# A change to a kernel

A Trainium2 kernel in Tile. Each change is traced through the code before it is run; then its result is given, and at the end why.

## The inputs

From the reference program:

~~~python
kernel_name = 'mk_flamingo_gated_d1_seqx_r4_1268f4'
~~~

The reference program's inputs, by name, type and shape:

~~~text
x: float32 [32, 112, 256]
ctx_1024: float32 [32, 375, 256]
g_xattn: float32 [1]
g_ffn: float32 [1]
L0_xattn_ln_m_g: float32 [256]
L0_xattn_ln_m_b: float32 [256]
L0_xattn_ln_l_g: float32 [256]
L0_xattn_ln_l_b: float32 [256]
L0_xattn_Wq: float32 [256, 1024]
L0_xattn_Wkv: float32 [256, 2048]
L0_xattn_Wout: float32 [1024, 256]
L0_ffn_gate_w: float32 [256, 8]
L0_ffn_w1: float32 [8, 256, 1024]
L0_ffn_b1: float32 [8, 1024]
L0_ffn_w2: float32 [8, 1024, 256]
L0_ffn_b2: float32 [8, 256]
~~~

## The kernel

This version passes the check below.

~~~python
from contextlib import ExitStack
import concourse.bass as bass
import concourse.tile as tile
from concourse import mybir
from concourse.masks import make_identity
from concourse._compat import with_exitstack
F32 = mybir.dt.float32
I32 = mybir.dt.int32
AF = mybir.ActivationFunctionType
ALU = mybir.AluOpType
AX = mybir.AxisListType
ET = mybir.EngineType
PSUM = bass.MemoryType.PSUM
EPS = 1e-5
HEADS = 16
DH = 64
BIG = 3.0e38
@with_exitstack
def kernel_body(
    ctx: ExitStack,
    tc: tile.TileContext,
    x: bass.AP,
    lat_ctx: bass.AP,
    g_xattn: bass.AP,
    g_ffn: bass.AP,
    ln_m_g: bass.AP,
    ln_m_b: bass.AP,
    ln_l_g: bass.AP,
    ln_l_b: bass.AP,
    wq: bass.AP,
    wkv: bass.AP,
    wout: bass.AP,
    gate_w: bass.AP,
    w1: bass.AP,
    b1: bass.AP,
    w2: bass.AP,
    b2: bass.AP,
    out: bass.AP,
):
    nc = tc.nc
    P = 128
    B, S, D = x.shape
    SC = lat_ctx.shape[1]
    INNER = wq.shape[1]
    E, _, FF = w1.shape
    KD = D // P
    NF = FF // P
    NP = HEADS // 2
    CC = 3
    CP = SC // CC
    NK = SC + S
    T = B * S
    CAP = T
    PADS = E * CAP
    NSLOT = 2 * T // P + E - 1
    NE = 6
    NB = 3
    SURE = NSLOT - 3
    AHEAD = 4
    C = D + 4
    TS = T // P
    SB = P // 16
    assert S == P - P // SB and B % SB == 0
    groups = [4] * 6 + [2, 2]
    begin = [sum(groups[:g]) for g in range(len(groups))]
    group = [(g, j) for g, n in enumerate(groups) for j in range(n)]
    chunks = [(c * CP, CP) for c in range(CC)] + [(SC, S)]
    NCK = 4
    KC = (NK + NCK - 1) // NCK
    NKP = NCK * KC
    keys = [(c * KC, min(KC, NK - c * KC)) for c in range(NCK)]
    def ended(b):
        return (SB - 1) * (b // SB) + b % SB - 1 if b % SB else None
    NG = NP // 2
    outf = out.rearrange("b s d -> (b s) d")
    xf = x.rearrange("b s d -> (b s) d")
    const = ctx.enter_context(tc.tile_pool(name="const", bufs=1))
    dram = ctx.enter_context(tc.tile_pool(name="dram", bufs=1, space=bass.MemoryType.DRAM))
    xg = dram.tile([E * CAP + P, C], F32, name="xg")
    b1d = dram.tile([E, P, NF], F32, name="b1d")
    gwd = dram.tile([E, D], F32, name="gwd")
    ident = const.tile([P, P], F32, name="ident")
    make_identity(nc, ident)
    nhalf = const.tile([P, 4], F32, name="nhalf")
    nc.gpsimd.memset(nhalf, -0.5)
    rank = const.tile([P, E], F32, name="rank")
    for e in range(E):
        nc.gpsimd.memset(rank[:, e : e + 1], float(E - e))
    eoff = const.tile([P, E], F32, name="eoff")
    for e in range(E):
        nc.gpsimd.memset(eoff[:, e : e + 1], float(e * CAP))
    ones = const.tile([P, P], F32, name="ones")
    nc.gpsimd.memset(ones, 1.0)
    before = const.tile([P, P], F32, name="before")
    nc.gpsimd.memset(before, 1.0)
    nc.gpsimd.affine_select(
        out=before,
        in_=before,
        pattern=[[1, P]],
        compare_op=ALU.is_gt,
        fill=0.0,
        base=0,
        channel_multiplier=-1,
    )
    tok = const.tile([P, TS], I32, name="tok")
    nc.gpsimd.iota(tok, pattern=[[P, TS]], base=0, channel_multiplier=1)
    pad = const.tile([P, C], F32, name="pad")
    nc.gpsimd.memset(pad, 0.0)
    nc.gpsimd.iota(
        pad[:, D + 1 : D + 2].bitcast(I32), pattern=[[0, 1]], base=0, channel_multiplier=1
    )
    tokf = const.tile([P, 2], F32, name="tokf")
    nc.vector.tensor_copy(tokf, tok[:, :2])
    slot = const.tile([P, P], F32, name="slot")
    nc.gpsimd.iota(
        slot, pattern=[[1, P]], base=0, channel_multiplier=0, allow_small_or_imprecise_dtypes=True
    )
    row = const.tile([P, 1], F32, name="row")
    nc.gpsimd.iota(
        row, pattern=[[0, 1]], base=0, channel_multiplier=P, allow_small_or_imprecise_dtypes=True
    )
    sums = {
        tag: [const.tile([P, E + 4], F32, name=f"sums{tag}_{n}") for n in range(4)] for tag in "ab"
    }
    for tag in "ab":
        for n in range(4):
            nc.gpsimd.memset(sums[tag][n], 0.0)
    lg = const.tile([P, TS, E], F32, name="lg")
    macc = const.tile([P, E], F32, name="macc")
    nc.gpsimd.memset(macc, 0.0)
    tg = const.tile([P, 3], F32, name="tg")
    gw_sb = const.tile([P, E, D], F32, name="gw_sb")
    lnT = const.tile([P, 4 * KD], F32, name="lnT")
    b1T = const.tile([P, E * NF], F32, name="b1T")
    def fill(n):
        q = CAP // P
        rows = xg[n * CAP : (n + 1) * CAP, :].rearrange("(q p) c -> p q c", p=P)
        nc.sync.dma_start(rows, pad.unsqueeze(1).to_broadcast([P, q, C]))
    if True:
        at = ctx
        mp = at.enter_context(tc.tile_pool(name="map", bufs=1))
        wp = at.enter_context(tc.tile_pool(name="wattn", bufs=1))
        small = at.enter_context(tc.tile_pool(name="small", bufs=3))
        proj = at.enter_context(tc.tile_pool(name="proj", bufs=2))
        rows = at.enter_context(tc.tile_pool(name="rows", bufs=2))
        rt = at.enter_context(tc.tile_pool(name="rt", bufs=2))
        soft = at.enter_context(tc.tile_pool(name="soft", bufs=2))
        ps_m = at.enter_context(tc.tile_pool(name="ps_m", bufs=4, space=PSUM))
        ps_s = at.enter_context(tc.tile_pool(name="ps_s", bufs=2, space=PSUM))
        ends, soon = ExitStack(), ExitStack()
        kvp = ends.enter_context(tc.tile_pool(name="kvp", bufs=2))
        qk = ends.enter_context(tc.tile_pool(name="qk", bufs=2))
        wkvp = ends.enter_context(tc.tile_pool(name="wkvp", bufs=1))
        io = soon.enter_context(tc.tile_pool(name="io", bufs=3, side="right"))
        wqp = soon.enter_context(tc.tile_pool(name="wqp", bufs=1, side="right"))
        lnrows = wqp.tile([4 * KD, P], F32, name="lnrows")
        b1rows = wqp.tile([E * NF, P], F32, name="b1rows")
        wq_sb = wqp.tile([P, KD, INNER], F32, name="wq_sb")
        half = INNER // 2
        w11, w12, w22, s1, s2, s3, s4 = (
            wkvp.tile([P, 2, half], F32, name=f"wkv_{n}")
            for n in ("11", "12", "22", "s1", "s2", "s3", "s4")
        )
        wo_sb = wp.tile([P, NP, D], F32, name="wo_sb")
        xin, cin = {}, {}
        kvT, tT, qT, kT, vv = {}, {}, {}, {}, {}
        outT, lat = {}, {}
        def load(b):
            xin[b] = io.tile([S, 1, D], F32, tag="xin", name=f"xin_{b}", bufs=4)
            nc.sync.dma_start(xin[b][:, 0, :], x[b])
            cin[b] = io.tile([CP, CC, D], F32, tag="cin", name=f"cin_{b}")
            rows = lat_ctx[b].rearrange("(p c) d -> p c d", c=CC)
            for lo, hi in ((0, S), (S, CP)):
                nc.sync.dma_start(cin[b][lo:hi], rows[lo:hi])
        def stat(st, mv, c, src):
            nc.vector.bn_stats(st[:, c, :], src)
            nc.vector.bn_aggr(mv[:, c, :], st[:, c, :])
        def ln_parts(b):
            st = small.tile([CP, CC + 1, 6], F32, tag="stc", name=f"stc_{b}")
            mv = small.tile([CP, CC + 1, 2], F32, tag="mvc", name=f"mvc_{b}")
            rs = small.tile([CP, CC + 1], F32, tag="rsc", name=f"rsc_{b}")
            def latents():
                stat(st[:S], mv[:S], CC, xin[b][:, 0, :])
                gp = nc.gpsimd
                ve = small.tile([CP, CC + 1], F32, tag="vec", name=f"vec_{b}")
                gp.tensor_scalar(ve[:, :CC], mv[:, :CC, 1], EPS, None, ALU.add)
                gp.tensor_tensor(rs[:, :CC], ve[:, :CC], nhalf[:CP, :CC], ALU.pow)
                v, e = mv[:S, CC, 1:2], ve[:S, CC:]
                gp.tensor_scalar(e, v, 1.0 + EPS, EPS * EPS, ALU.mult, ALU.add)
                gp.tensor_tensor(rs[:S, CC:], e, nhalf[:S, :1], ALU.pow)
            def apply(dst, src, rows, c, r):
                nc.vector.tensor_scalar(
                    dst, src, mv[:rows, c, 0:1], rs[:rows, r : r + 1], ALU.subtract, ALU.mult
                )
            def latents_apply():
                lat[b] = io.tile([S, 1, D], F32, tag="lat", name=f"lat_{b}", bufs=2)
                apply(lat[b][:, 0, :], xin[b][:, 0, :], S, CC, CC)
            first = [lambda c=c: stat(st, mv, c, cin[b][:, c, :]) for c in range(CC)]
            then = [
                lambda c=c: apply(cin[b][:, c, :], cin[b][:, c, :], CP, c, c) for c in range(CC)
            ]
            return first + [latents], then + [latents_apply]
        def turn(b, k, eng=None):
            if b % 2 == 0 and k == 0:
                kvT[b // 2] = kvp.tile([P, KD, 2, NKP], F32, tag="kvT", name=f"kvT_{b}")
                nc.gpsimd.memset(kvT[b // 2][:, :, :, NK:], 0.0)
            ps = ps_m.tile([P, 512], F32, tag="m", name=f"ps_turn_{b}_{k}")
            for c, (o, n) in enumerate(chunks):
                src = cin[b][:, c, :] if c < CC else lat[b][:, 0, :]
                nc.tensor.transpose(
                    ps[:, o : o + n], src[:, k * P : (k + 1) * P], ident[:n, :n]
                )
            dst = kvT[b // 2][:, k, b % 2, :]
            for lo, hi, v in ((0, SC, 0), (SC, NK, 2)):
                bias = lnT[:, (v + 1) * KD + k : (v + 1) * KD + k + 1]
                scale = lnT[:, v * KD + k : v * KD + k + 1]
                if eng is None:
                    nc.scalar.activation(
                        dst[:, lo:hi], ps[:, lo:hi], AF.Identity, bias=bias, scale=scale
                    )
                else:
                    eng.tensor_scalar(dst[:, lo:hi], ps[:, lo:hi], scale, bias, ALU.mult, ALU.add)
        def q_unit(g, i):
            qT[g, i] = qk.tile([P, 2, S], F32, tag="qT", name=f"qT_{g}_{i}", bufs=6)
            ps = ps_m.tile([P, 2, S], F32, tag="m", name=f"ps_q_{g}_{i}")
            for k in range(KD):
                nc.tensor.matmul(
                    ps,
                    lhsT=wq_sb[:, k, i * P : (i + 1) * P],
                    rhs=kvT[g][:, k, :, SC:NK],
                    start=(k == 0),
                    stop=(k == KD - 1),
                )
            nc.scalar.mul(qT[g, i], ps, DH**-0.5)
        def weight_sums(kv, i):
            a, b, d, e, f, g, h = (w[:, kv, i * P : (i + 1) * P] for w in (w11, w12, w22, s1, s2, s3, s4))
            nc.gpsimd.tensor_tensor(e, g, d, ALU.add)
            nc.gpsimd.tensor_tensor(f, e, a, ALU.subtract)
            nc.gpsimd.tensor_tensor(h, b, f, ALU.subtract)
            nc.gpsimd.tensor_tensor(g, a, g, ALU.subtract)
        def input_sums(g):
            (a0, b0), (a1, b1) = ([kvT[g][:, k, u, :] for u in range(2)] for k in range(KD))
            tT[g] = kvp.tile([P, 4, NKP], F32, tag="tT", name=f"tT_{g}")
            t1, t2, t3, t4 = (tT[g][:, n, :] for n in range(4))
            return [
                lambda o=o, l=l, r=r: nc.gpsimd.tensor_tensor(o, l, r, ALU.subtract)
                for o, l, r in ((t1, b0, a0), (t2, b1, t1), (t3, b1, b0), (t4, a1, t2))
            ]
        def k_plain(b, i):
            ps = ps_m.tile([P, 512], F32, tag="m", name=f"ps_k_{b}_{i}")
            for k, w in enumerate(((w11, w12), (s3, w22))[i // NG]):
                c = (i % NG) * P
                nc.tensor.matmul(
                    ps[:, :NK],
                    lhsT=w[:, 0, c : c + P],
                    rhs=kvT[b // 2][:, k, b % 2, :NK],
                    start=(k == 0),
                    stop=(k == KD - 1),
                )
            kT[b, i] = qk.tile([P, NK], F32, tag="kT", name=f"kT_{b}_{i}", bufs=6)
            nc.scalar.copy(kT[b, i], ps[:, :NK])
        def seven(kv, j):
            g, i = divmod(j, NG)
            a, b = 2 * g, 2 * g + 1
            (a0, _), (a1, b1) = ([kvT[g][:, k, u, :] for u in range(2)] for k in range(KD))
            t1, t2, t3, t4 = (tT[g][:, n, :] for n in range(4))
            v = {}
            def new(at, n):
                if kv == 0:
                    if n is None:
                        v[at] = qk.tile([P, NK], F32, tag="tmpk", name=f"tmpk_{j}", bufs=1)
                    else:
                        v[at] = kT[n] = qk.tile(
                            [P, NK], F32, tag="kT", name=f"kT_{n[0]}_{n[1]}", bufs=6
                        )
                elif n is None:
                    v[at] = qk.tile([KC, NCK, P], F32, tag="tmpv", name=f"tmpv_{j}", bufs=1)
                else:
                    v[at] = vv[j][:, :, n[0] - a, n[1] // NG, :]
            def product(n, w, x):
                if kv == 0:
                    ps = ps_m.tile([P, 512], F32, tag="m", name=f"ps_k_{j}_{n}")[:, :NK]
                    nc.tensor.matmul(
                        ps, lhsT=w[:, 0, i * P : (i + 1) * P], rhs=x[:, :NK], start=True, stop=True
                    )
                else:
                    ps = ps_m.tile([KC, NCK, P], F32, tag="m", name=f"ps_v_{j}_{n}")
                    for c in range(NCK):
                        nc.tensor.matmul(
                            ps[:, c, :],
                            lhsT=x[:, c * KC : (c + 1) * KC],
                            rhs=w[:, 1, i * P : (i + 1) * P],
                            start=True,
                            stop=True,
                        )
                return ps
            def add(o, l, r):
                nc.gpsimd.tensor_tensor(v[o], v[l], v[r], ALU.add)
            def p1():
                if kv == 1:
                    vv[j] = proj.tile([KC, NCK, 2, 2, P], F32, tag="vv", name=f"vv_{j}")
                new("11", (a, i))
                nc.scalar.copy(v["11"], product(1, w11, a0))
            def p6():
                new("t", None)
                nc.scalar.copy(v["t"], product(6, s2, t2))
                add("t", "11", "t")
            def p7():
                new("21", (a, i + NG))
                nc.scalar.copy(v["21"], product(7, s3, t3))
                add("21", "t", "21")
            def p5():
                new("22", (b, i + NG))
                nc.scalar.copy(v["22"], product(5, s1, t1))
                new("12", (b, i))
                add("12", "t", "22")
                add("22", "21", "22")
            def last(at, n, w, x):
                nc.vector.tensor_tensor(v[at], product(n, w, x), v[at], ALU.add)
            return (
                [p1, p6, p7, p5],
                [
                    lambda: last("11", 2, w12, a1),
                    lambda: last("21", 4, w22, t4),
                    lambda: last("12", 3, s4, b1),
                ],
            )
        pss, nmx, ex, sm, exT = {}, {}, {}, {}, {}
        def heads_of(n):
            g, m = divmod(n, 2 * NG)
            return 2 * g + m % 2, (m // 2, m // 2 + NG)
        def scores(n):
            b, pairs = heads_of(n)
            for i in pairs:
                ps = ps_s.tile([S, 2, 512], F32, tag="s", name=f"ps_s_{b}_{i}")
                for j in range(2):
                    r = slice(j * DH, (j + 1) * DH)
                    nc.tensor.matmul(
                        ps[:, j, :NK],
                        lhsT=qT[b // 2, i][r, b % 2, :],
                        rhs=kT[b, i][r, :],
                        start=True,
                        stop=True,
                    )
                pss[b, i] = ps
            for i in pairs:
                nmx[b, i] = soft.tile([S, 2], F32, tag="nmx", name=f"nmx_{b}_{i}", bufs=4)
                nc.vector.tensor_reduce(
                    nmx[b, i], pss[b, i][:, :, :NK], AX.X, ALU.max, negate=True
                )
        def exps(n, p):
            b, i = heads_of(n)[0], heads_of(n)[1][p]
            ps = pss.pop((b, i))
            t = soft.tile([S, 2, NKP], F32, tag="ex", name=f"ex_{b}_{i}", bufs=4)
            nc.gpsimd.memset(t[:, :, NK:], 0.0)
            sm[b, i] = soft.tile([S, 2], F32, tag="sm", name=f"sm_{b}_{i}", bufs=4)
            for j in range(2):
                nc.scalar.activation(
                    t[:, j, :NK],
                    ps[:, j, :NK],
                    AF.Exp,
                    bias=nmx[b, i][:, j : j + 1],
                    accum_out=sm[b, i][:, j : j + 1],
                )
            ex[b, i] = t
        def norm(n, p):
            b, i = heads_of(n)[0], heads_of(n)[1][p]
            rc = soft.tile([S, 2], F32, tag="rc", name=f"rc_{b}_{i}", bufs=4)
            nc.vector.reciprocal(rc, sm.pop((b, i)))
            for j in range(2):
                nc.vector.tensor_scalar_mul(
                    ex[b, i][:, j, :NK], ex[b, i][:, j, :NK], rc[:, j : j + 1]
                )
        def turn_attn(n, h):
            b, i, j = heads_of(n)[0], heads_of(n)[1][h // 2], h % 2
            ps = ps_m.tile([KC, NCK, S], F32, tag="m", name=f"ps_t_{b}_{i}_{j}")
            for c in range(NCK):
                nc.tensor.transpose(
                    ps[:, c, :], ex[b, i][:, j, c * KC : (c + 1) * KC], ident[:S, :S]
                )
            exT[b, i, j] = soft.tile([KC, NCK, S], F32, tag="exT", name=f"exT_{b}_{i}_{j}", bufs=9)
            nc.vector.tensor_copy(exT[b, i, j], ps)
        def attend(j):
            g, i = divmod(j, NG)
            ps = ps_m.tile([P, 2, 2 * S], F32, tag="m", name=f"ps_o_{j}")
            for r in range(2):
                for x in range(2):
                    for c, (_, m) in enumerate(keys):
                        for y in range(2):
                            nc.tensor.matmul(
                                ps[y * DH : (y + 1) * DH, r, x * S : (x + 1) * S],
                                lhsT=vv[j][:m, c, x, r, y * DH : (y + 1) * DH],
                                rhs=exT[2 * g + x, i + r * NG, y][:m, c, :],
                                start=(c == 0),
                                stop=(c == NCK - 1),
                            )
            t, end = 2 * g * S, 2 * (g + 1) * S
            while t < end:
                slab, at = divmod(t, P)
                n = min(P - at, end - t)
                if slab not in outT:
                    outT[slab] = soft.tile([P, NP, P], F32, tag="outT", name=f"outT_{slab}", bufs=3)
                o = t - 2 * g * S
                nc.scalar.copy(outT[slab][:, i::NG, at : at + n], ps[:, :, o : o + n])
                t += n
        xr, sel, topv = {}, {}, {}
        ps_p, rsx, mvx, x1 = {}, {}, {}, {}
        def load_slab(i):
            x1[i] = rows.tile([P, D], F32, tag="x1", name=f"x1_{i}")
            nc.sync.dma_start(x1[i], xf[i * P : (i + 1) * P, :])
        def project(i):
            g, j = group[i]
            if j == 0:
                xr[g] = rows.tile([P, groups[g], 2, C], F32, tag="xr", name=f"xr_{g}")
                nc.gpsimd.memset(xr[g][:, :, :, D + 2 :], 0.0)
            ps_p[i] = ps_m.tile([P, D], F32, tag="m", name=f"ps_p_{i}")
            heads = outT.pop(i)
            for c in range(NP):
                nc.tensor.matmul(
                    ps_p[i],
                    lhsT=heads[:, c, :],
                    rhs=wo_sb[:, c, :],
                    start=(c == 0),
                    stop=(c == NP - 1),
                )
        def residual(i):
            nc.vector.scalar_tensor_tensor(
                x1[i], ps_p.pop(i), tg[:, 0:1], x1[i], ALU.mult, ALU.add
            )
            nc.sync.dma_start(outf[i * P : (i + 1) * P, :], x1[i])
            st = small.tile([P, 1, 6], F32, tag="stx", name=f"stx_{i}")
            mvx[i] = small.tile([P, 1, 2], F32, tag="mvx", name=f"mvx_{i}")
            stat(st, mvx[i], 0, x1[i])
            ve = small.tile([P, 1], F32, tag="vex", name=f"vex_{i}")
            nc.gpsimd.tensor_scalar(ve, mvx[i][:, 0, 1:2], EPS, None, ALU.add)
            rsx[i] = small.tile([P, 1], F32, tag="rsx", name=f"rsx_{i}")
            nc.gpsimd.tensor_tensor(rsx[i], ve, nhalf[:, :1], ALU.pow)
        def normed(i):
            g, j = group[i]
            nc.vector.tensor_scalar(
                xr[g][:, j, 0, :D], x1[i], mvx[i][:, 0, 0:1], rsx[i], ALU.subtract, ALU.mult
            )
            nc.gpsimd.tensor_copy(xr[g][:, j, 1, :D], xr[g][:, j, 0, :D])
        def logits_of(i, lo, hi):
            g, j = group[i]
            for e in range(lo, hi):
                junk = rt.tile([P, D], F32, tag="junk", name=f"junk_{i}_{e}", bufs=1)
                nc.vector.tensor_tensor_reduce(
                    junk,
                    xr[g][:, j, 0, :D],
                    gw_sb[:, e, :],
                    1.0,
                    0.0,
                    ALU.mult,
                    ALU.add,
                    lg[:, i, e : e + 1],
                )
        def over_e(v):
            return v.unsqueeze(2).to_broadcast([P, v.shape[1], E])
        def over_b(v, n):
            return v.unsqueeze(1).to_broadcast([P, n, E])
        def first_largest(src, n, g):
            mx = rt.tile([P, src.shape[1]], F32, tag=f"mx{n}", name=f"mx{n}_{g}")
            nc.vector.tensor_reduce(mx, src, AX.X, ALU.max)
            at = rt.tile([P, src.shape[1], E], F32, tag=f"sel{n}", name=f"sel{n}_{g}")
            nc.vector.tensor_tensor(at, src, over_e(mx), ALU.is_equal)
            nc.vector.tensor_tensor(at, at, over_b(rank, src.shape[1]), ALU.mult)
            top = rt.tile([P, src.shape[1]], F32, tag=f"top{n}", name=f"top{n}_{g}")
            nc.vector.tensor_reduce(top, at, AX.X, ALU.max)
            nc.vector.tensor_tensor(at, at, over_e(top), ALU.is_equal)
            return mx, at
        outgoing = []
        def route_parts(g):
            RG, b0 = groups[g], begin[g]
            logits = lg[:, b0 : b0 + RG, :]
            v = {}
            def new(tag, shape, dtype=F32):
                v[tag] = rt.tile(shape, dtype, tag=tag, name=f"{tag}_{g}")
                return v[tag]
            def first_choice():
                v["m1"], v["s1"] = first_largest(logits, 1, g)
            def second_choice():
                rest = new("rest", [P, RG, E])
                nc.vector.scalar_tensor_tensor(rest, v["s1"], -BIG, logits, ALU.mult, ALU.add)
                v["m2"], v["s2"] = first_largest(rest, 2, g)
                th = new("th", [P, RG])
                nc.vector.tensor_tensor(th, v["m1"], v["m2"], ALU.subtract)
            def counts():
                both = new("both", [P, RG, E])
                nc.vector.tensor_tensor(both, v["s1"], v["s2"], ALU.add)
                had = new("had", [P, RG, E])
                nc.vector.tensor_copy(had[:, 0, :], macc)
                for j in range(1, RG):
                    nc.vector.tensor_tensor(
                        had[:, j, :], had[:, j - 1, :], both[:, j - 1, :], ALU.add
                    )
                nc.vector.tensor_tensor(macc, had[:, RG - 1, :], both[:, RG - 1, :], ALU.add)
            def places():
                ps = ps_m.tile([P, RG, E], F32, tag="m", name=f"ps_pos_{g}")
                v["ps"] = ps
                nc.tensor.matmul(
                    ps, lhsT=before, rhs=v["both"], start=True, stop=False
                )
                nc.tensor.matmul(ps, lhsT=ones, rhs=v["had"], start=False, stop=True)
            def tanh():
                nc.scalar.activation(v["th"], v["th"], AF.Tanh, scale=0.5)
            def gates():
                half = new("half", [P, RG])
                nc.vector.tensor_scalar(half, v["th"], tg[:, 2:3], None, ALU.mult)
                nc.vector.tensor_scalar(xr[g][:, :, 0, D], half, tg[:, 2:3], None, ALU.add)
                nc.vector.tensor_scalar(
                    xr[g][:, :, 1, D], half, -1.0, tg[:, 2:3], ALU.mult, ALU.add
                )
                for k in range(2):
                    nc.gpsimd.tensor_copy(
                        xr[g][:, :, k, D + 1].bitcast(I32), tok[:, b0 : b0 + RG]
                    )
            def slots_of():
                place = new("place", [P, RG, E])
                nc.vector.tensor_tensor(place, v["ps"], over_b(eoff, RG), ALU.add)
                slot = new("slot", [P, 2, RG])
                for k, s in enumerate((v["s1"], v["s2"])):
                    nc.vector.tensor_tensor(s, s, place, ALU.mult)
                    nc.vector.tensor_reduce(slot[:, k, :], s, AX.X, ALU.add)
                sloti = new("sloti", [P, 2, RG], I32)
                nc.vector.tensor_copy(sloti, slot)
                for j in range(RG):
                    for k in range(2):
                        outgoing.append(
                            lambda j=j, k=k: nc.gpsimd.indirect_dma_start(
                                out=xg[:, :],
                                out_offset=bass.IndirectOffsetOnAxis(
                                    ap=sloti[:, k, j : j + 1], axis=0
                                ),
                                in_=xr[g][:, j, k, :],
                                in_offset=None,
                            )
                        )
            def strangers():
                far = new("far", [P, 2, E])
                nc.vector.tensor_tensor(
                    far, tokf.unsqueeze(2).to_broadcast([P, 2, E]), v["ps"][:, :2, :], ALU.subtract
                )
                nc.vector.scalar_tensor_tensor(
                    far, v["both"][:, :2, :], float(T), far, ALU.mult, ALU.add
                )
            def stranger_hits(j, e):
                v["hit"] = rt.tile([P, 2, P], F32, tag="hit", name=f"hit_{j}_{e}", bufs=1)
                nc.vector.tensor_tensor(
                    v["hit"],
                    slot.unsqueeze(1).to_broadcast([P, 2, P]),
                    v["far"][:, j, e : e + 2].unsqueeze(2).to_broadcast([P, 2, P]),
                    ALU.is_equal,
                )
            def stranger_ids(j, e):
                if j == 0 and e == 0:
                    new("one", [P, E])
                ps = ps_m.tile([P, 2], F32, tag="m", name=f"ps_ids_{j}_{e}")
                for n in range(2):
                    nc.tensor.matmul(
                        ps[:, n : n + 1],
                        lhsT=v["hit"][:, n, :],
                        rhs=tokf[:, j : j + 1],
                        start=True,
                        stop=True,
                    )
                at = v["one"][:, e : e + 2]
                if j == 0:
                    nc.vector.tensor_copy(at, ps)
                else:
                    nc.vector.tensor_tensor(at, ps, at, ALU.add)
            def strangers_out():
                idi = new("idi", [P, E], I32)
                nc.vector.tensor_copy(idi, v["one"])
                nc.sync.dma_start(
                    xg[:PADS, D + 1 : D + 2].rearrange("(e p) o -> p e o", p=CAP)[:P].bitcast(I32),
                    idi.unsqueeze(2),
                )
            pads = strangers, stranger_hits, stranger_ids, strangers_out
            if g == 0:
                return first_choice, second_choice, tanh, counts, places, gates, slots_of, pads
            return first_choice, second_choice, tanh, counts, places, gates, slots_of
        def counted():
            ps = ps_m.tile([P, E], F32, tag="m", name=f"ps_count_{nc.next_id()}")
            nc.tensor.matmul(ps, lhsT=ones, rhs=macc, start=True, stop=True)
            return ps
        def whole_blocks(tag, rows_, less, up):
            whole = mp.tile([P, E], I32, name=f"whole{tag}")
            if less is None:
                nc.vector.tensor_scalar(whole, rows_, up, None, ALU.add)
            else:
                nc.vector.scalar_tensor_tensor(whole, rows_, up, less, ALU.add, ALU.subtract)
            nc.vector.tensor_single_scalar(whole, whole, -P, op=ALU.bitwise_and)
            size = sums[tag][0]
            nc.vector.tensor_copy(size[:, 4:], whole)
            for n in range(3):
                src, dst = sums[tag][n : n + 2]
                nc.vector.tensor_tensor(
                    dst[:, 4:], src[:, 4:], src[:, 4 - (1 << n) : E + 4 - (1 << n)], ALU.add
                )
            return size[:, 4:], sums[tag][3][:, 3:]
        def located(tag, first, start, last):
            begun = mp.tile([P, E], F32, name=f"begun{tag}")
            where = mp.tile([P, 4], F32, name=f"where{tag}")
            one = mp.tile([P, 1], F32, name=f"one{tag}")
            nc.vector.tensor_scalar(begun, first[:, :E], row, None, ALU.is_le)
            nc.vector.tensor_reduce(where[:, 0:1], begun, AX.X, ALU.add)
            nc.vector.tensor_tensor(
                begun[:, : E - 1], begun[:, : E - 1], begun[:, 1:], ALU.subtract
            )
            step = mp.tile([P, E], F32, name=f"step{tag}")
            nc.vector.tensor_tensor(step, start, first[:, :E], ALU.subtract)
            nc.vector.tensor_tensor(step, step, begun, ALU.mult)
            nc.vector.tensor_reduce(one, step, AX.X, ALU.add)
            nc.vector.tensor_tensor(where[:, 1:2], one, row, ALU.add)
            yield
            nc.vector.tensor_scalar(one, row, float(-NB * P), None, ALU.add)
            nc.vector.tensor_scalar(begun, first[:, :E], one, None, ALU.is_le)
            nc.vector.tensor_reduce(one, begun, AX.X, ALU.add)
            if last is not None:
                nc.vector.tensor_tensor(one, one, last, ALU.add)
            nc.vector.tensor_tensor(where[:, 2:3], one, where[:, 0:1], ALU.not_equal)
            nc.vector.tensor_scalar(where[:, 0:1], where[:, 0:1], -1.0, None, ALU.add)
            nc.vector.memset(where[:, 3:4], 1.0)
            if last is not None:
                nc.vector.tensor_tensor(one, row, first[:, E : E + 1], ALU.is_lt)
                nc.vector.tensor_copy(where[:, 3:4], one)
                r = where[:, 1:2]
                nc.vector.tensor_scalar(r, r, float(-PADS), None, ALU.add)
                nc.vector.tensor_scalar(r, r, one, float(PADS), ALU.mult, ALU.add)
            wherei = mp.tile([P, 4], I32, name=f"wherei{tag}")
            nc.vector.tensor_copy(wherei, where)
            found["ab".index(tag)] = wherei
        found = {}
        def locate_early():
            full, first = whole_blocks("a", found.pop("ps"), None, 0.0)
            taken = mp.tile([P, E], F32, name="taken")
            nc.vector.tensor_scalar(
                taken, first[:, :E], -1.0, float(NE * P), ALU.mult, ALU.add
            )
            nc.vector.tensor_scalar(taken, taken, 0.0, None, ALU.max)
            nc.vector.tensor_tensor(taken, taken, full, ALU.min)
            found["taken"] = taken
            found["start"] = mp.tile([P, E], F32, name="start")
            nc.vector.tensor_tensor(found["start"], taken, eoff, ALU.add)
            yield
            yield from located("a", first, eoff, None)
            yield
            last = found["last"] = mp.tile([P, 1], F32, name="last")
            begun = mp.tile([P, E], F32, name="begunl")
            nc.vector.tensor_scalar(last, row, float((NE - NB) * P), None, ALU.add)
            nc.vector.tensor_scalar(begun, first[:, :E], last, None, ALU.is_le)
            nc.vector.tensor_reduce(last, begun, AX.X, ALU.add)
            nc.vector.tensor_scalar(begun[:, :1], row, float(NB * P), None, ALU.is_lt)
            nc.vector.tensor_tensor(last, last, begun[:, :1], ALU.mult)
            yield
        def locate_late():
            _, first = whole_blocks("b", found.pop("ps"), found["taken"], float(P - 1))
            for _ in located("b", first, found["start"], found["last"]):
                pass
        weights_of = []
        def weight_buffers(pool, n):
            weights_of.append(
                (
                    pool.tile([P, KD, FF], F32, name=f"w1_{n}"),
                    pool.tile([P, NF], F32, name=f"b1_{n}"),
                    pool.tile([P, NF, D], F32, name=f"w2_{n}"),
                    pool.tile([P, D], F32, name=f"b2_{n}"),
                )
            )
        xs, xsT, hid, psy, ys = {}, {}, {}, {}, {}
        def number(t, n, most, engines=(ET.SP,)):
            late, i = (0, t) if t < NE else (1, t - NE)
            return nc.values_load(
                found[late][i : i + 1, n : n + 1],
                engines=list(engines),
                min_val=0,
                max_val=most,
                skip_runtime_bounds_check_because="made above from counts that add up to 2 * T",
            )
        def fetch_rows(t):
            r = number(t, 1, PADS)
            i, new = (t - NE) % (AHEAD + 1 + NE), AHEAD + 1
            if t < NE or i >= new:
                xs[t] = found["early"].tile([P, C], F32, tag="xs", name=f"xs_{t}", bufs=NE)
            else:
                xs[t] = found["rows"].tile([P, C], F32, tag="xs", name=f"xs_{t}", bufs=new)
            nc.sync.dma_start(xs[t], xg[bass.ds(r, P), :])
        def fetch_weights(t):
            e = number(t, 0, E - 1)
            new = {"cond": number(t, 2, 1)} if t >= NB else {}
            w1t, b1t, w2t, b2t = weights_of[t % NB]
            for dst, src in (
                (w1t, w1[bass.ds(e, 1)].rearrange("o (k p) f -> p (o k) f", p=P)),
                (b1t, b1d[bass.ds(e, 1)].rearrange("o p c -> p (o c)")),
                (w2t, w2[bass.ds(e, 1)].rearrange("o (c p) d -> p (o c) d", p=P)),
                (b2t, b2[bass.ds(e, 1), :].to_broadcast([P, D])),
            ):
                nc.sync.dma_start(dst, src, **new)
        def turn_rows(t, copy=None):
            ps = ps_m.tile([P, KD, P], F32, tag="m", name=f"ps_x_{t}")
            for k in range(KD):
                nc.tensor.transpose(ps[:, k, :], xs[t][:, k * P : (k + 1) * P], ident)
            xsT[t] = found["tiles"].tile([P, KD, P], F32, tag="xsT", name=f"xsT_{t}")
            (copy or nc.vector.tensor_copy)(xsT[t], ps)
        def hidden(t, lo=0, hi=NF):
            w1t, b1t, _, _ = weights_of[t % NB]
            if lo == 0:
                hid[t] = found["tiles"].tile([P, NF, P], F32, tag="h", name=f"h_{t}")
            for f in range(lo, hi):
                ps = ps_m.tile([P, P], F32, tag="m", name=f"ps_h_{t}_{f}")
                for k in range(KD):
                    nc.tensor.matmul(
                        ps,
                        lhsT=w1t[:, k, f * P : (f + 1) * P],
                        rhs=xsT[t][:, k, :],
                        start=(k == 0),
                        stop=(k == KD - 1),
                    )
                nc.scalar.activation(hid[t][:, f, :], ps, AF.Gelu, bias=b1t[:, f : f + 1])
        def second(t):
            w2t = weights_of[t % NB][2]
            psy[t] = ps_s.tile([P, D], F32, tag="s", name=f"ps_y_{t}")
            for f in range(NF):
                nc.tensor.matmul(
                    psy[t],
                    lhsT=hid[t][:, f, :],
                    rhs=w2t[:, f, :],
                    start=(f == 0),
                    stop=(f == NF - 1),
                )
        def biased(t):
            ys[t] = found["tiles"].tile([P, D], F32, tag="y", name=f"y_{t}")
            nc.vector.tensor_tensor(ys[t], psy.pop(t), weights_of[t % NB][3], ALU.add)
        def combine(t):
            if t not in ys:
                biased(t)
            y = ys.pop(t)
            nc.vector.tensor_scalar(y, y, xs[t][:, D : D + 1], None, ALU.mult)
            nc.gpsimd.indirect_dma_start(
                out=outf,
                out_offset=bass.IndirectOffsetOnAxis(
                    ap=xs[t][:, D + 1 : D + 2].bitcast(I32), axis=0
                ),
                in_=y,
                in_offset=None,
                compute_op=ALU.add,
            )
        def others(ends):
            ends.close()
            more = ctx.enter_context(tc.tile_pool(name="wexp2", bufs=1))
            found["rows"] = ctx.enter_context(tc.tile_pool(name="rows2", bufs=1))
            found["tiles"] = ctx.enter_context(tc.tile_pool(name="tiles", bufs=2))
            for n in range(1, NB):
                weight_buffers(more, n)
            for t in range(1, NB):
                fetch_weights(t)
        order = ExitStack()
        order.enter_context(
            tc.manual_schedule(engines={ET.PE, ET.DVE, ET.Activation, ET.SP, ET.Pool})
        )
        load(0)
        for n, v in enumerate((ln_m_g, ln_m_b, ln_l_g, ln_l_b)):
            nc.scalar.dma_start(
                lnrows[n * KD : (n + 1) * KD, :], v.rearrange("(k p) -> k p", p=P)
            )
        def key_value_weights(eng, kv, lo, hi):
            for w, k, h in ((w11, 0, 0), (s3, 0, 1), (w12, 1, 0), (w22, 1, 1)):
                c = kv * INNER + h * half
                eng.dma_start(w[:, kv, lo:hi], wkv[k * P : (k + 1) * P, c + lo : c + hi])
        def query_weights(eng, lo, hi):
            for h in range(2):
                c = slice(h * half + lo, h * half + hi)
                eng.dma_start(wq_sb[:, :, c], wq[:, c].rearrange("(k p) f -> p k f", p=P))
        key_value_weights(nc.scalar, 0, 0, 2 * P)
        load(1)
        query_weights(nc.scalar, 0, 2 * P)
        key_value_weights(nc.sync, 1, 0, 2 * P)
        key_value_weights(nc.sync, 0, 2 * P, half)
        load(2)
        query_weights(nc.sync, 2 * P, half)
        key_value_weights(nc.sync, 1, 2 * P, half)
        load(3)
        nc.sync.dma_start(tg[:, 0:1], g_xattn.partition_broadcast(P))
        nc.sync.dma_start(tg[:, 1:2], g_ffn.partition_broadcast(P))
        nc.sync.dma_start(wo_sb, wout.rearrange("(c p) d -> p c d", p=P))
        nc.sync.dma_start(b1rows, b1.rearrange("e (c p) -> (e c) p", p=P))
        nc.sync.dma_start(gwd, gate_w.rearrange("d e -> e d"), allow_slow_non_contiguous=True)
        nc.sync.dma_start(gw_sb, gwd.unsqueeze(0).to_broadcast([P, E, D]))
        nc.sync.dma_start(xg[PADS : PADS + P, :], pad)
        (f0, t0), (f1, t1), (ln_now, ln_then) = (ln_parts(b) for b in range(3))
        def do(parts):
            for part in parts:
                part()
        def idle(w):
            ps = ps_m.tile([P, 4, P], F32, tag="m", name=f"ps_idle_{w}")
            nc.tensor.matmul(
                ps, lhsT=ones, rhs=ones.unsqueeze(1).to_broadcast([P, 4, P]), start=True, stop=True
            )
        idle(0)
        ps = ps_m.tile([P, 4 * KD], F32, tag="m", name="ps_ln")
        nc.tensor.transpose(ps, lnrows, ident[: 4 * KD, : 4 * KD])
        for w in range(1, 4):
            idle(w)
        do(f0)
        nc.vector.tensor_copy(lnT, ps)
        do(t0)
        turn(0, 0)
        turn(0, 1, nc.vector)
        for i in (0, NG):
            k_plain(0, i)
        do(f1)
        weight_sums(0, 1)
        do(t1)
        turn(1, 0)
        turn(1, 1, nc.vector)
        for i in (0, NG):
            q_unit(0, i)
        sums_now = input_sums(0)
        do(sums_now)
        scores(0)
        exps(0, 0)
        k_plain(1, 0)
        exps(0, 1)
        k_plain(1, NG)
        norm(0, 0)
        weight_sums(1, 0)
        ahead, behind = {}, {}
        (ahead[0, 1], behind[0, 1]) = seven(0, 1)
        do(ahead[0, 1][:1])
        q_unit(0, 1)
        norm(0, 1)
        do(ahead[0, 1][1:])
        do(ln_now)
        def b1_turned():
            ps = ps_m.tile([P, E * NF], F32, tag="m", name="ps_b1")
            nc.tensor.transpose(ps, b1rows, ident[: E * NF, : E * NF])
            nc.vector.tensor_copy(b1T, ps)
            nc.sync.dma_start(
                b1d.rearrange("e p c -> p e c"), b1T.rearrange("p (e c) -> p e c", e=E)
            )
        LAST = B * NG
        fills = {1: 3, 2: 3, 3: 2}
        sums_at = {0: (0, 2), 1: (1, 1), 2: (0, 3), 3: (1, 2), 4: (0, 0), 5: (1, 3)}
        filled, due, extra = 0, LAST, []
        for n in range(LAST):
            if n % NG == 0:
                b = n // NG
                if b + 4 < B:
                    load(b + 4)
                for _ in range(fills.get(b, 0)):
                    fill(filled)
                    filled += 1
            g, m = divmod(n, 2 * NG)
            jk, jv, odd = (n + 3) // 2, n // 2, n % 2
            for kv, j in ((0, jk), (1, jv)):
                if (kv, j) not in ahead and j < LAST // 2:
                    ahead[kv, j], behind[kv, j] = seven(kv, j)
            none = [lambda: None] * 4
            if n < LAST - 4:
                one, two = ((1, jv), (0, jk))[odd], ((0, jk), (1, jv))[odd]
                one, two = ahead.get(one, none), behind[two]
                slots = [[two[0], one[0]], [two[1]], [one[1], two[2]], [one[2]], [one[3]]]
            else:
                slots = [[], [], [], [], []]
                if n == LAST - 4:
                    for slot_, unit in zip(slots, behind[0, jk]):
                        slot_.append(unit)
                if n < LAST - 2:
                    j = LAST // 2 - 2 + odd
                    if (1, j) not in ahead:
                        ahead[1, j], behind[1, j] = seven(1, j)
                    one, two = ahead[1, j], behind[1, j]
                    for slot_, units in zip(slots, (one[:2], one[2:3], one[3:], two[:2], two[2:])):
                        slot_ += units
            qn = [n] if n < LAST - 8 else {LAST - 8: [n, n + 1], LAST - 7: [n + 1, n + 2, n + 3]}.get(n, [])
            for n_ in qn:
                qg, qi = divmod((n_ + 3) // 2, NG)
                if qg < B // 2:
                    slots[1].insert(0, lambda qg=qg, i=qi + NG * (1 - n_ % 2): q_unit(qg, i))
            pe = [[], [], [], [], []]
            dve = [[], [], [], []]
            if n in sums_at:
                dve[1].append(lambda: weight_sums(*sums_at[n]))
            nb = 2 * g + 2
            if nb < B:
                if m in (0, 2):
                    for h in range(4):
                        dve[h].append(ln_then[h])
                if m == 1:
                    pe[1] += [lambda k=k: turn(nb, k) for k in range(KD)]
                    ln_now, ln_then = ln_parts(nb + 1)
                if m == 3:
                    pe[1] += [lambda k=k: turn(nb + 1, k) for k in range(KD)]
                if m == 4:
                    for h, part in enumerate(input_sums(g + 1)):
                        dve[h].append(part)
                if m == 7 and nb + 2 < B:
                    ln_now, ln_then = ln_parts(nb + 2)
                if m == 1 or (m == 7 and nb + 2 < B):
                    for h in range(4):
                        dve[h].append(ln_now[h])
            if n == 1:
                nc.scalar.activation(tg[:, :2], tg[:, :2], AF.Tanh)
                nc.scalar.mul(tg[:, 2:3], tg[:, 1:2], 0.5)
            if n == 3:
                dve[2].append(b1_turned)
            for u in range(2):
                i = ended(2 * g - 2 + u) if g > 0 else None
                if m == 6 + u and ended(2 * g + u) is not None and g + 1 < B // 2:
                    load_slab(ended(2 * g + u))
                if i is None:
                    continue
                if m == 0:
                    pe[2 + 2 * u].append(lambda i=i: project(i))
                if m == u:
                    dve[3 - 3 * u].append(lambda i=i: residual(i))
                if m == 2 + 2 * u:
                    dve[0].append(lambda i=i: normed(i))
                    for h in range(1, 4):
                        dve[h].append(lambda h=h, i=i: logits_of(i, 2 * h - 2, 2 * h))
                if m == 3 + 2 * u:
                    dve[0].append(lambda i=i: logits_of(i, 6, 8))
                    if group[i][1] == groups[group[i][0]] - 1:
                        due, todo = n + 1, group[i][0]
            if n == due:
                r = route_parts(todo)
                dve[1].append(r[0])
                dve[2] += r[1:3]
                dve[3].append(r[3])
            if n == due + 1:
                pe[0].append(r[4])
                dve[0].append(r[5])
                if todo > 0:
                    dve[1].append(r[6])
                else:
                    far, hits, ids, ids_out = r[7]
                    dve[1].append(far)
                    at = [(j, e) for j in range(2) for e in range(0, E, 2)]
                    extra = [[lambda: None]]
                    for k in range(len(at) + 1):
                        extra.append([lambda p=p: ids(*p) for p in at[k - 1 : k] if k > 0])
                        extra[-1] += [lambda p=p: hits(*p) for p in at[k : k + 1]]
                    extra += [[ids_out], [r[6]]]
            if n == LAST - 9:
                pe[0].append(lambda: found.update(ps=counted()))
                early = locate_early()
                dve[1].append(lambda: next(early))
            if n == LAST - 8:
                for h in range(3):
                    dve[h].append(lambda: next(early))
            if n == LAST - 6:
                soon.close()
                weight_buffers(ctx.enter_context(tc.tile_pool(name="wexp", bufs=1, side="right")), 0)
                found["early"] = ctx.enter_context(tc.tile_pool(name="early", bufs=1, side="right"))
                for t in range(NE):
                    fetch_rows(t)
                fetch_weights(0)
            if n == LAST - 2:
                pe[0] += [lambda: others(ends), lambda: turn_rows(0)]
                pe[1] += [lambda: hidden(0, 0, 2)]
                pe[2] += [lambda: hidden(0, 2, 4)]
                pe[3].append(lambda: hidden(0, 4, 6))
                pe[4] += [lambda: hidden(0, 6, 8), lambda: turn_rows(1, nc.scalar.copy)]
            if n == LAST - 1:
                for h in range(4):
                    pe[h].append(lambda h=h: hidden(1, 2 * h, 2 * h + 2))
                pe[4].append(lambda: turn_rows(2, nc.scalar.copy))
            if n > 0 and n % 2 == 0:
                attend(n // 2 - 1)
            more = n + 1 < LAST
            if more:
                scores(n + 1)
                exps(n + 1, 0)
            for h in range(5):
                for unit in slots[h] + pe[h]:
                    unit()
                if h == 4:
                    break
                turn_attn(n, h)
                for part in dve[h]:
                    part()
                if outgoing:
                    outgoing.pop(0)()
                if extra:
                    do(extra.pop(0))
                if more and h == 0:
                    exps(n + 1, 1)
                if more and h in (1, 3):
                    norm(n + 1, h // 2)
        i, g = TS - 2, len(groups) - 1
        while outgoing:
            outgoing.pop(0)()
        for u in range(2):
            load_slab(i + u)
        attend(LAST // 2 - 1)
        hidden(2, 0, 1)
        for u in range(2):
            project(i + u)
        residual(i)
        second(0)
        residual(i + 1)
        normed(i)
        hidden(2, 1, 2)
        normed(i + 1)
        logits_of(i, 0, E)
        biased(0)
        logits_of(i + 1, 0, E)
        fetch_weights(3)
        first_choice, second_choice, tanh, counts, places, gates, slots_of = route_parts(g)
        turn_rows(3, nc.scalar.copy)
        hidden(2, 2, 5)
        first_choice()
        second_choice()
        tanh()
        hidden(2, 5, 8)
        counts()
        second(1)
        places()
        found["ps"] = counted()
        gates()
        slots_of()
        while outgoing:
            outgoing.pop(0)()
        locate_late()
        combine(0)
        combine(1)
        fetch_weights(4)
        for t in range(NE, NE + AHEAD):
            fetch_rows(t)
        hidden(3)
        turn_rows(4)
        second(2)
        combine(2)
        fetch_weights(5)
        def run(begin, end, follow):
            for t in range(begin, end):
                hidden(t)
                if t + 1 < end:
                    turn_rows(t + 1)
                if t > begin or follow:
                    second(t - 1)
                    combine(t - 1)
                if NE <= t < end - AHEAD:
                    fetch_rows(t + AHEAD)
                if follow and t + 2 < end:
                    fetch_weights(t + 2)
            second(end - 1)
            combine(end - 1)
        run(4, SURE, True)
        order.close()
        more = number(SURE, 3, 1, (ET.SP, ET.PE, ET.DVE, ET.Activation, ET.Pool))
        with tc.If(more):
            for t in range(SURE, NSLOT):
                fetch_rows(t)
                fetch_weights(t)
            turn_rows(SURE)
            run(SURE, NSLOT, False)
_INS = [
    "x", "ctx_1024", "g_xattn", "g_ffn",
    "L0_xattn_ln_m_g", "L0_xattn_ln_m_b", "L0_xattn_ln_l_g", "L0_xattn_ln_l_b",
    "L0_xattn_Wq", "L0_xattn_Wkv", "L0_xattn_Wout",
    "L0_ffn_gate_w", "L0_ffn_w1", "L0_ffn_b1", "L0_ffn_w2", "L0_ffn_b2",
]
_OUTS = [((32, 112, 256), "float32")]
def kernel(**inputs):
    import numpy as _np
    import concourse.bacc as _bacc
    import concourse.tile as _tile
    from concourse import mybir as _mybir
    from concourse.bass_utils import run_bass_kernel_spmd as _run
    nc = _bacc.Bacc("TRN2", target_bir_lowering=False, num_devices=1)
    arrays, args = {}, []
    for name in _INS:
        a = _np.ascontiguousarray(inputs[name])
        arrays[f"in_{name}_dram"] = a
        args.append(nc.dram_tensor(f"in_{name}_dram", a.shape, _mybir.dt.from_np(a.dtype), kind="ExternalInput").ap())
    for i, (shape, dtype) in enumerate(_OUTS):
        dt = _mybir.dt.from_np(_np.dtype(dtype))
        args.append(nc.dram_tensor(f"out_{i}_dram", shape, dt, kind="ExternalOutput").ap())
    with _tile.TileContext(nc) as tc:
        kernel_body(tc, *args)
    r = _run(nc, [arrays], core_ids=[0])
    got = tuple(r.results[0][f"out_{i}_dram"] for i in range(len(_OUTS)))
    return got[0]
~~~

## The check

Each version is built for the chip and then run in the instruction-level simulator with its race detector on. The run must end, and the outputs must be finite and agree with the reference within bounds. A version can fail by a data race, a semaphore race, a deadlock, NaN or inf, wrong values, a read of memory that it has not written, or a refusal by the build. The simulator fills memory that was never written with NaN and refuses most reads of bytes that still belong to an earlier tile. Tile gives a tile its slot at its first write; tiles of one tag take their slots in the order in which the code first writes them, while other ready work may be reordered; a deadlock over slots is found when the kernel is built. The race detector takes semaphore waits and drains, with what follows from them, as order. Queue order serves between TensorE's matmuls and transposes, except in the row-tile case below; on another engine it does not order a compute instruction's write after an earlier compute instruction's read, whatever the distance. It also counts as data races, when nothing orders them, two engines on one PSUM bank and 32-partition quadrant, reads included; two matmuls from different row tiles of one tiling mode into one bank and quadrant; and two Pool instructions in which different Q7 cores both read or both write the same 16 partitions, the cores being counted from each operand's start partition. A wait on an engine's compute instruction covers its earlier compute instructions. Most reads of SBUF or PSUM bytes last written under another tensor's name are refused, padding included.

## Change 1, to the kernel above

~~~diff
--- before.py
+++ after.py
@@ -164,7 +164,7 @@
         wo_sb = wp.tile([P, NP, D], F32, name="wo_sb")
         xin, cin = {}, {}
         kvT, tT, qT, kT, vv = {}, {}, {}, {}, {}
-        outT, lat = {}, {}
+        outT, lat, shift = {}, {}, {}
         def load(b):
             xin[b] = io.tile([S, 1, D], F32, tag="xin", name=f"xin_{b}", bufs=4)
             nc.sync.dma_start(xin[b][:, 0, :], x[b])
@@ -188,9 +188,12 @@
                 v, e = mv[:S, CC, 1:2], ve[:S, CC:]
                 gp.tensor_scalar(e, v, 1.0 + EPS, EPS * EPS, ALU.mult, ALU.add)
                 gp.tensor_tensor(rs[:S, CC:], e, nhalf[:S, :1], ALU.pow)
+                gp.tensor_scalar(ve, mv[:, :, 0], -1.0, None, ALU.mult)
+                gp.tensor_tensor(ve, ve, rs, ALU.mult)
+                shift[b] = ve
             def apply(dst, src, rows, c, r):
-                nc.vector.tensor_scalar(
-                    dst, src, mv[:rows, c, 0:1], rs[:rows, r : r + 1], ALU.subtract, ALU.mult
+                nc.scalar.activation(
+                    dst, src, AF.Identity, bias=shift[b][:rows, c : c + 1], scale=rs[:rows, r : r + 1]
                 )
             def latents_apply():
                 lat[b] = io.tile([S, 1, D], F32, tag="lat", name=f"lat_{b}", bufs=2)
@@ -368,9 +371,7 @@
             rc = soft.tile([S, 2], F32, tag="rc", name=f"rc_{b}_{i}", bufs=4)
             nc.vector.reciprocal(rc, sm.pop((b, i)))
             for j in range(2):
-                nc.vector.tensor_scalar_mul(
-                    ex[b, i][:, j, :NK], ex[b, i][:, j, :NK], rc[:, j : j + 1]
-                )
+                nc.scalar.mul(ex[b, i][:, j, :NK], ex[b, i][:, j, :NK], rc[:, j : j + 1])
         def turn_attn(n, h):
             b, i, j = heads_of(n)[0], heads_of(n)[1][h // 2], h % 2
             ps = ps_m.tile([KC, NCK, S], F32, tag="m", name=f"ps_t_{b}_{i}_{j}")
~~~

### Trace

1. Hunks in order.
   - Hunk 1 adds a Python dictionary `shift` beside `outT, lat`. It touches no memory.
   - Hunk 2, in `latents()`, adds two Pool instructions. One writes all of `ve` from `mv[:, :, 0]` times -1.0, and the other multiplies `ve` by `rs`. `ve` is then stored in `shift[b]`. Tags `vec`, `mvc` and `rsc` of pool `small` (bufs=3) are touched.
   - Hunk 2, in `apply`, moves the normalisation from VectorE to an ScalarE `activation` with `AF.Identity`, scale `rs` and bias `shift[b]`. It touches `cin`, `lat`, `xin`, `rs` and `ve`.
   - Hunk 3, in `norm`, moves the softmax scaling of `ex` by `rc` from VectorE to `nc.scalar.mul`.

2. Shapes. The output is (32, 112, 256), so B=32, S=112, D=256, KD=2, and `assert S == P - P // SB` gives 128-16=112. CC=3, so `mv` is [CP, 4, 2], while `rs` and `ve` are [CP, 4]. SC is `lat_ctx.shape[1]`, 375 by the input list's `ctx_1024`. The load loop is `for lo, hi in ((0, S), (S, CP))` over `cin[b][lo:hi]`, so the second piece has rows only when CP>112. `rs[:S, CC:]` also needs CP of at least 112.
   The code also writes `kvT[b // 2][:, :, :, NK:]` with NKP=4*KC. For that pad to hold a column, NK=3*CP+112 must not be a multiple of 4, so CP is not a multiple of 4 and CP=112 is excluded. `ident[:n, :n]` with n=CP caps CP at 128. So CP lies strictly between 112 and 128.

3. Arithmetic of the new affine. The old form is (src - mean) * rs. The new one is `func(scale * in + bias)` with scale=rs and bias=-mean*rs, which is algebraically equal. The Trainium skill (ScalarE: Activation LUTs) gives that formula, with scale and bias allowed as per-partition pointers. Column c of `shift[b]` holds the bias for chunk c. Column CC holds the latents' one, and its scale is `rs[:S, 3:4]`, as before. No value fault for rows that were written.

4. Who writes the bytes read by `gp.tensor_scalar(ve, mv[:, :, 0], -1.0, None, ALU.mult)`? It reads rows 0..CP-1 of columns 0, 1, 2 and 3 at element 0.
   - Columns 0..2 come from `stat(st, mv, c, cin[b][:, c, :])`, whose `bn_aggr(mv[:, c, :], ...)` covers all CP rows. These are written.
   - Column 3 comes from `stat(st[:S], mv[:S], CC, xin[b][:, 0, :])`, whose `bn_aggr` writes `mv[:S, 3, :]`, rows 0..111 only.
   - Rows 112..CP-1 of `mv[:, 3, 0]` have no writer. No memset covers `mvc`, and `ln_parts` has no other store to it.

5. Could an earlier tile have filled them? For b=0 the `mvc` tile takes its first slot of `small`, a pool opened on `ctx` before any other use of that space. For b=1 and b=2 the other two slots are fresh as well. At b=3 the slot of b=0 returns, and that tile did not write these rows either; even if it had, the bytes would belong to an earlier tile. So the rows are unwritten on the first trip, a middle one and the last (b=31) alike.

6. Same question for the second instruction, `gp.tensor_tensor(ve, ve, rs, ALU.mult)`. `rs[:, :CC]` is written for CP rows by the pow. Column CC is written by `gp.tensor_tensor(rs[:S, CC:], e, nhalf[:S, :1], ALU.pow)`, rows 0..111 only. So `rs[112:CP, 3]` is also unwritten when read. The code before the change kept clear of both regions: `ve[:S, CC:]`, `mv[:S, CC, 1:2]`, and `apply` with rows=S for column CC.

7. Does it matter that the bad lanes are never consumed? `latents_apply` uses `shift[b][:112, 3:4]`, and the three chunk applies use columns 0..2. The NaN in `ve[112:, 3]` therefore reaches no output. The check nevertheless counts a read of memory that the version has not written, and the read itself occurs in the first `do(f0)`, at the end of `latents()`. The unused result does not close the suspicion.

8. Ordering of the new accesses on `ve`. `ve` is overwritten after both pow instructions read it. Under Tile those same-tile write-after-read and read-after-write pairs get waits. Every operand starts at partition 0, so Pool core k serves the same 16 partitions in each instruction. That closes for races. The ScalarE reads of `shift[b]` and `rs` are tracked tile accesses also, and closed.

9. Slot lifetime of `vec`. `ve` now lives until `apply`. At the start, tiles 0, 1 and 2 fill three slots. `ln_parts(3)` runs at n=1, with its `latents()` in `dve[3]`, after the `ln_then` of b=2 at n=0 and after `do(t0)`. The slot of tile 0 is already read out by then. Later batches alternate in the same way, first statistics and then apply before the next `latents()`. No cycle.

10. Hunk 3. `rc` is [S, 2] fp32 in SBUF, and `rc[:, j : j + 1]` is a [112, 1] scale. The in-place operand is an identical access, so no partial overlap arises. `ex` is read by `turn_attn` in a later step of the loop: `norm(n + 1, ...)` sits in steps h=1 and 3 of trip n, before `turn_attn(n + 1, ...)`. For the first trip `norm(0, 0)` and `norm(0, 1)` precede the loop. Whether `nc.scalar.mul` accepts a tensor for its constant is not shown. An ACTIVATE takes a per-partition scale pointer by the Trainium skill (ScalarE: Activation LUTs), so the hardware operand is legal.

11. Weighing. The certain fault is the pair of full-tile reads of step 4 and step 6, met on every schedule at b=0, well before any attention output. The fill is NaN, so NaN on the way is its other possible face; but the cause met first is the read of never-written rows 112..CP-1 of column 3 in `mv`. No race, deadlock or value fault stands ahead of it. The forecast is failure by a read of memory that was never written.

Verdict before the run: it reads memory that it has not written, or goes out of bounds (chance of passing: 6 in 100).

### Result

The version read memory that it had not written, or went out of bounds.

~~~text
RuntimeError: Attempt to read data for sbuf tensor mvc_0_234 (id: 51) accessed memory that's partially uninitialized
~~~

## Trying a fix

Steps 4 and 6 found this fault. The tensor mvc_0_234 is mv for b=0; the tensor_scalar over mv[:, :, 0] takes its column CC beyond row S. The following multiply has the same slip in rs, so both instructions must be split by written rows.

~~~diff
--- before.py
+++ after.py
@@ -189,6 +189,8 @@
                 gp.tensor_scalar(e, v, 1.0 + EPS, EPS * EPS, ALU.mult, ALU.add)
                 gp.tensor_tensor(rs[:S, CC:], e, nhalf[:S, :1], ALU.pow)
-                gp.tensor_scalar(ve, mv[:, :, 0], -1.0, None, ALU.mult)
-                gp.tensor_tensor(ve, ve, rs, ALU.mult)
+                gp.tensor_scalar(ve[:, :CC], mv[:, :CC, 0], -1.0, None, ALU.mult)
+                gp.tensor_tensor(ve[:, :CC], ve[:, :CC], rs[:, :CC], ALU.mult)
+                gp.tensor_scalar(e, mv[:S, CC, 0:1], -1.0, None, ALU.mult)
+                gp.tensor_tensor(e, e, rs[:S, CC:], ALU.mult)
                 shift[b] = ve
             def apply(dst, src, rows, c, r):
~~~

Columns 0 to 2 are read over CP rows and column CC over S rows, exactly where mv and rs are written, and apply reads shift[b] within the same bounds. Two more Pool instructions per batch use no new space and start at partition 0. The remaining risk is that the first stop hid a later fault, or that the changed rounding of the affine moves a near-tied expert choice. Both look small. Chance of passing: 88 in 100.

The patched version passed the check.

The pass confirms that the reads by column group were enough. The patched version was not run on a chip. The patch cures the fault: no instruction reads the unwritten rows of `mv` or `rs` any more. It keeps every part of the change and adds two Pool instructions per batch. Zeroing `mv` and `rs` in `ln_parts` before the statistics would be another place. The `rs` part was never tested alone.

## Why change 1 failed

The deciding rule is the check's own: most reads of bytes that the version has not written are refused, whether the result is used or not. Before the change slicing protected these lines: `mv[:, :CC, 1]` on CP rows and `mv[:S, CC, 1:2]` on S rows.

Only the checker objects: the operations are elementwise, and `shift[b][:rows, c : c + 1]`, with rows equal to S for column `CC`, never consumes the stray lanes. A chip would compute garbage there and discard it (not run).

The trace in hindsight. The forecast was right, by the real cause. Steps 4 and 7 decided it and hold: one matched each column of `mv` with the rows its writer covers, the other refused to let the unused lanes excuse the read.

Step 2 excluded CP of 112 and 128 by assuming that the pad memset on `[NK:]` may not be empty; the input list gives SC=375, so CP=125. The failing run settles that CP exceeds 112.

Step 6 named a second unwritten read, `rs` column `CC`; the run stopped before reaching it, and the patched version does not have it. Step 10 left open whether `nc.scalar.mul` accepts a tensor; the patched version keeps that line and passes, so it is accepted.

To carry over. When a change merges per-column operations on a tile into one full-tile operation, compare the rows each column's writer covers with the rows now read, even where the extra lanes are never consumed.
